# Transformer block: rotary latent attention and a routed eight-expert feed-forward layer

A Trainium2 kernel in raw Bass, and a series of changes to it. Each change is traced through the code, then its result is given.

The attention phase runs eight head pairs over four batches as 32 units of sixteen steps. In each step TensorE fills score tiles in three PSUM banks and ScalarE exponentiates them into four `probs` slots. VectorE and GpSimd share the low parts by `DVE_STEPS` and `POOL_STEPS`, and TensorE multiplies by the values two steps later. Between these, the `FEED` jobs of the next unit (projection, values, row maxima, their transposes) and the output jobs of the previous one pass through three further PSUM banks. Counting semaphores such as `aux_ready`, `aux_taken`, `lo_pool` and `lo_dve` order the engines, and a later phase routes the tokens through the experts.

## The inputs

The reference program's inputs, by name, type and shape:

~~~text
L0_attn_x: float32 [4, 1024, 128]
L0_attn_w_down_q: float32 [64, 128]
L0_attn_w_down_kv: float32 [64, 128]
L0_attn_w_up_q: float32 [1024, 64]
L0_attn_w_up_k: float32 [1024, 64]
L0_attn_w_up_v: float32 [1024, 64]
L0_attn_w_out: float32 [128, 1024]
L0_attn_ln_scale: float32 [128]
L0_attn_ln_bias: float32 [128]
L0_ffn_router_kernel_DE: float32 [128, 8]
L0_ffn_kernel_gating_EDF: float32 [8, 128, 256]
L0_ffn_kernel_up_EDF: float32 [8, 128, 256]
L0_ffn_kernel_down_EFD: float32 [8, 256, 128]
~~~

## The kernel

This version passes the check below. Parts that the changes do not touch are left out, as marked.

~~~python
from contextlib import ExitStack
from itertools import count
import numpy as np
import concourse.bass as bass
from concourse import mybir
F32 = mybir.dt.float32
F32R = mybir.dt.float32r
F16 = mybir.dt.float16
BF16 = mybir.dt.bfloat16
U32 = mybir.dt.uint32
ALU = mybir.AluOpType
ACT = mybir.ActivationFunctionType
AX = mybir.AxisListType.X
P = 128
B, S, D = 4, 1024, 128
H, DH = 16, 64
E, F = 8, 256
LN_EPS = 1e-5
ROPE_BASE = 10000.0
SCALE = 1.0 / 8.0
TILES = S // P
HALF = 512
CHUNKS = S // HALF
PAIRS = H // 2
STEPS = 16
FT = F // P
VW = 130
VLO = VW - DH
WBLOCKS = 5
LAST = PAIRS * B - 1
EXPERT_UNITS = CHUNKS * E
TURNS = EXPERT_UNITS * FT
ROUTE_TURNS = (22, 24, 25, 26, 27, 28, 29, 30)
SPLIT_LAG = 2
DOWN_LAG = 4
HALF_TILES = HALF // P
ROUTE = 17
FEED = ([("proj", a, c, swap) for a in range(2) for c in range(CHUNKS) for swap in range(2)]
        + [("value", 0, c, 0) for c in range(CHUNKS)]
        + [("max", 0, t, c) for t in range(TILES) for c in range(CHUNKS)]
        + [("max", 1, 0, c) for c in range(CHUNKS)] + [("turn", 0, 0, 0)]
        + [("max", 1, t, c) for t in range(1, TILES) for c in range(CHUNKS)] + [("turn", 1, 0, 0)])
NFEED = len(FEED)
FEED_AT = {job: n for n, job in enumerate(FEED)}
ATTN = [("attn", 0, c, 0) for c in range(CHUNKS)]
OUT = [("out", 0, c, 0) for c in range(CHUNKS)]
FEED_IN = {0: FEED[0:3], 1: FEED[3:6], 2: FEED[6:8], 3: FEED[8:10], 4: FEED[10:12], 5: FEED[12:16], 6: FEED[16:18],
           7: FEED[18:22], 8: FEED[22:24], 9: FEED[24:27], 10: FEED[27:30], 11: FEED[30:33], 12: FEED[33:36],
           13: FEED[36:39], 14: FEED[39:43], 15: FEED[43:44]}
FINISH_IN = {6: ATTN, 8: OUT}
SCORE_BANKS, JOB_BANKS = 3, 3
KEY_TILES = 2 * STEPS
WEIGHTS_STEP, WOUT_STEP = 4, 12
POOL_STEPS = (4, 6, 7, 8, 10, 11, 12, 14)
DVE_STEPS = tuple(s for s in range(STEPS) if s not in POOL_STEPS)
LAG = 2
def jobs_in(step, feeds, finishes):
    return (FINISH_IN.get(step, []) if finishes else []) + (FEED_IN.get(step, []) if feeds else [])
IN_ORDER = [job for step in range(STEPS) for job in jobs_in(step, True, True)]
BANK_OF = {job: n % JOB_BANKS for n, job in enumerate(IN_ORDER)}
def low_parts_done(step):
    own = POOL_STEPS if step % STEPS in POOL_STEPS else DVE_STEPS
    return own is POOL_STEPS, len(own) * (step // STEPS) + own.index(step % STEPS) + 1
def program(nc, x, w_pairs, w_out, w_down, ln_scale, ln_bias, router, w_gate, w_up, w_dn,
            rope_cos, rope_sin, identity, expert_rows, expert_ids, out):
    with ExitStack() as ctx:
        def sb(name, shape, dt=F32, where=ctx):
            return where.enter_context(nc.sbuf_tensor(name, shape, dt))
        def sem(name):
            return ctx.enter_context(nc.semaphore(name))
        psum = ctx.enter_context(nc.psum_tensor("psum", [P, 8, HALF], F32))
        score_ps = [psum[:, i] for i in range(SCORE_BANKS)]
        bank = [psum[:, SCORE_BANKS + i] for i in range(JOB_BANKS)]
        outacc = psum[:, 6:8]
        latent_ps = [psum[:, 2 * i:2 * i + 2] for i in range(2)]
        turn_ps = psum[:, 4:6]
        gate_ps = [psum[:, i] for i in range(2)]
        up_ps = [psum[:, 2 + i] for i in range(2)]
        wrow_ps = psum[:, 4]
        down_ps = psum[:, 5]
        side_ps = [psum[:, 6 + i] for i in range(2)]
        def flat(t):
            return t.rearrange("p a n -> p (a n)")
# ... lines 84 to 96 left out
            def sb1(name, shape, dt=F32):
                return sb(name, shape, dt, phase)
# ... lines 99 to 234 left out
        def batch_of(t, b):
            return t[:, bass.ds(b * TILES, TILES), :]
        def in_dram(t, b):
            return t[bass.ds(b, 1)].rearrange("b (t p) d -> p (b t) d", p=P)
        @block.sync
        def _(sp):
# ... lines 241 to 244 left out
            def load_weights(pair):
                sp.dma_start(w_raw[:], w_pairs[bass.ds(pair, 1)].rearrange("a p c n -> p (a c) n")).then_inc(raw_in, 16)
                sp.dma_start(wo_raw[:], w_out[bass.ds(pair, 1)].rearrange("a p n -> (a p) n")).then_inc(wo_in, 16)
            load_weights(0)
            def put(dst, src, h, signal):
                sp.dma_start(dst.bitcast(F32), src[h * DH:(h + 1) * DH, :].bitcast(F32)).then_inc(signal, 16)
            def feed(n, par, first):
# ... lines 252 to 260 left out
                for h in range(2):
# ... lines 262 to 264 left out
                    put(k_ones[h][0:DH, :], rot[1], h, score_in[h])
                    sp.wait_ge(aux_taken, n * NFEED + (FEED_AT[("turn", h, 0, 0)] + 1))
                    for part in range(2):
                        sp.dma_start(q_max[h][DH + part:DH + part + 1, :].bitcast(F32),
# ... lines 269 to 294 left out
        def _(pe):
            def free(n, m, before):
                if before in ATTN:
                    pe.wait_ge(out_taken, 4 * m + (ATTN.index(before) + 1))
                elif before in OUT:
                    pe.wait_ge(out_taken, 4 * m + (OUT.index(before) + 3))
                elif before is not None:
                    pe.wait_ge(aux_taken, n * NFEED + (FEED_AT[before] + 1))
            def feed_job(n, b, bank, which):
                kind, a, t, c = which
                if kind == "proj":
                    for w in (w_hi, w_lo):
                        mm = pe.matmul(bank, w[:, 2 * a + c, :], c_both[a][b][:, t * HALF:(t + 1) * HALF],
                                       start=w is w_hi, stop=w is w_lo)
                elif kind == "value":
                    for i in range(HALF // P):
                        for w in (w_hi, w_lo):
                            k0 = t * HALF + i * P
                            mm = pe.matmul(bank[:, i * P:(i + 1) * P], c_both[1][b][:, k0:k0 + P], w[:, 4, :],
                                           start=w is w_hi, stop=w is w_lo)
                elif kind == "max":
                    if which == ("max", 0, 0, 0):
                        pe.wait_ge(qk_hi_done, 2 * n + 2)
                    rows = slice(a * DH, (a + 1) * DH)
                    mm = pe.matmul(bank, qk_hi[0][rows, t * P:(t + 1) * P], qk_hi[1][rows, c * HALF:(c + 1) * HALF],
                                   start=True, stop=True)
                else:
                    pe.wait_ge(max_split, 2 * n + (a + 1))
                    mm = pe.transpose(bank[0:2 * TILES, 0:P], max_parts[a][:].bitcast(F32), ident[:])
                mm.then_inc(aux_ready, 1)
            def turn_attention(m, bank, c):
                pe.wait_ge(o_done, m * 4 + (3 + c))
                for t in range(HALF // P):
                    mm = pe.transpose(bank[:, t * P:(t + 1) * P], attn[:, c * (HALF // P) + t, :], ident[:])
                mm.then_inc(out_ready, 1)
            def project_out(m, bank, c):
                pe.wait_ge(out_taken, 4 * m + (c + 1))
                for k, (w, a) in enumerate(((wo_hi, aT_hi), (wo_lo, aT_hi), (wo_hi, aT_lo))):
                    mm = pe.matmul(bank, w[:], a[:, c * HALF:(c + 1) * HALF], start=k == 0, stop=k == 2)
                mm.then_inc(out_ready, 1)
            def score(g, par, s, i, first):
                h, qh, kp = s // 8, s % 8 // 4, s % 4
                tile = 2 * s + i
                at = tile % SCORE_BANKS
                if tile >= SCORE_BANKS:
                    pe.wait_ge(probs_done, g * KEY_TILES + (tile - SCORE_BANKS + 1))
                elif not first:
                    pe.wait_ge(probs_done, g * KEY_TILES - ((KEY_TILES - 1 - at) % SCORE_BANKS))
                if i == 0 and s % 8 == 0:
                    pe.wait_ge(both_in[h], 64 * g + 64)
                    pe.wait_ge(score_in[h], 32 * g + 32)
                    pe.wait_ge(rows_put[h], 32 * g + 32)
                k0 = (2 * kp + i) * P
                pe.matmul(score_ps[at], k_twice[par][h][:, k0:k0 + P],
                          q_both[par][h][:, qh * HALF:(qh + 1) * HALF], start=True, stop=False)
                mm = pe.matmul(score_ps[at], k_ones[h][:, k0:k0 + P],
                               q_max[h][:, qh * HALF:(qh + 1) * HALF], start=False, stop=True)
                mm.then_inc(scores_ready, 1)
            def values(g, par, s, i, first):
                t = s % STEPS
                h, kp = t // 8, t % 4
                pool, count = low_parts_done(s)
                if i == 0:
                    if s == 0:
                        pe.wait_ge(aux_taken, g * NFEED + (FEED_AT[("value", 0, 1, 0)] + 1))
                    if kp == 0 and not (first and s == 0):
                        pe.wait_ge(o_copied, g * 4 + s // 4)
                    pe.wait_ge(lo_pool if pool else lo_dve, g * 8 + count)
                high = probs[t % 4][:, i, :].bitcast(BF16).rearrange("p (n two) -> p n two", two=2)
                v = vsl[par][:, 2 * kp + i, h, :]
                for q in range(4):
                    acc = outacc[:, q // 2, q % 2 * VW:(q % 2 + 1) * VW]
                    opens = kp == 0 and i == 0 and q % 2 == 0
                    pe.matmul(acc, high[:, q * P:(q + 1) * P, 1], v, start=opens, stop=False, skip_group_check=True)
                    mm = pe.matmul(acc[:, 0:VLO], probs_lo[t % 4][:, i, q * P:(q + 1) * P], v[:, 0:VLO],
                                   start=False, stop=kp == 3 and i == 1, skip_group_check=True)
                if i == 1:
                    mm.then_inc(pv_done, 1)
            def attend(g, b, pair, feeds, finishes):
                par = b % 2
                in_bank = {BANK_OF[job]: (g, job) for job in FEED}
                for s in range(STEPS):
                    jobs = jobs_in(s, feeds, finishes)
                    for k in range(4):
                        if k < 2:
                            score(g, par, s, k, not finishes)
                        elif s >= LAG or finishes:
                            values(g, par if s >= LAG else 1 - par, s - LAG, k - 2, not finishes)
                        if k < len(jobs):
                            which, at = jobs[k], BANK_OF[jobs[k]]
                            free(in_bank[at][0], g - 1, in_bank[at][1])
                            if which in ATTN:
                                turn_attention(g - 1, bank[at], which[2])
                            elif which in OUT:
                                if which == OUT[0] and b == 1:
                                    pe.wait_ge(wo_done, pair + 1)
                                project_out(g - 1, bank[at], which[2])
                            else:
                                if which == FEED[0] and b == B - 1:
                                    pe.wait_ge(w_done, pair + 2)
                                feed_job(g + 1, (b + 1) % B, bank[at], which)
                            in_bank[at] = (g + 1, which)
            pe.wait_ge(consts_in, 16 * len(first_consts))
            pe.wait_ge(fills_done, 1)
            for b in range(B):
                pe.wait_ge(n_ready, b + 1)
                if b:
                    pe.wait_ge(h_done, b)
                for t in range(TILES):
                    mm = pe.transpose(flat(turn_ps)[:, t * P:(t + 1) * P], n_front[:, t, :], ident[:])
                mm.then_inc(n_turned, 1)
                pe.wait_ge(h_done, b + 1)
                if b:
                    pe.wait_ge(c_lo_done, 2 * b)
                for i in range(2):
                    for c in range(CHUNKS):
                        mm = pe.matmul(latent_ps[i][:, c, :], wd_sb[:, i * P:(i + 1) * P], hT[:, c * HALF:(c + 1) * HALF],
# ... lines 412 to 416 left out
            for which in FEED:
                at = BANK_OF[which]
                free(0, None, in_bank.get(at))
                feed_job(0, 0, bank[at], which)
                in_bank[at] = which
            attend(0, 0, 0, True, False)
            with pe.Fori(0, PAIRS - 1) as pair:
# ... lines 424 to 428 left out
            for s in range(STEPS, STEPS + LAG):
                for i in range(2):
                    values(LAST, (B - 1) % 2, s - LAG, i, False)
            free(None, LAST - 1, OUT[-1])
            for c in range(CHUNKS):
                turn_attention(LAST, bank[BANK_OF[ATTN[c]]], c)
            for c in range(CHUNKS):
                project_out(LAST, bank[BANK_OF[OUT[c]]], c)
            def turn_tokens(side, src, at, signal):
                for t in range(HALF_TILES):
                    mm = pe.transpose(side_ps[side][:, t * P:(t + 1) * P], src(at * HALF_TILES + t), ident[:])
                mm.then_inc(signal, 1)
            def channels(t):
                return o_now[:, t * P:(t + 1) * P]
            def normed(t):
                return z_sb[:, t, :]
            def expert_sums(t):
                return dT[:, t % HALF_TILES * P:(t % HALF_TILES + 1) * P]
            def router_logits(n):
                pe.wait_ge(z_copied, CHUNKS * n + CHUNKS)
                for t in range(TILES):
                    mm = pe.matmul(side_ps[0][:, t * E:(t + 1) * E], zT[:, t * P:(t + 1) * P], router_sb[:],
                                   start=True, stop=True)
                mm.then_inc(logits_ready, 1)
            def turn_routing(n):
                pe.wait_ge(route_dve, ROUTE * n + ROUTE)
                for c in range(CHUNKS):
                    for t in range(HALF_TILES):
                        mm = pe.transpose(side_ps[1 - c][0:2 * E, t * P:(t + 1) * P],
                                          w_both[:, c * HALF_TILES + t, :], ident[:])
                    mm.then_inc(w_turned, 1)
            def hidden(dst, w_hi, w_lo, e, ft, c):
                f0 = e * F + ft * P
                for k, (w, z) in enumerate(((w_hi, zT_hi), (w_lo, zT_hi), (w_hi, zT_lo))):
                    mm = pe.matmul(dst, w[:, f0:f0 + P], z[:, c * HALF:(c + 1) * HALF], start=k == 0, stop=k == 2)
                return mm
# ... lines 465 to 482 left out
            def expert_turns(b, first, front):
                n = b + 1
                for v in range(TURNS):
# ... lines 486 to 505 left out
                    if v == 6 and not first:
                        pe.wait_ge(res_done, CHUNKS * n + 2) if front else pe.wait_ge(wT_done, CHUNKS * b + 2)
                        pe.wait_ge(dT_done, CHUNKS * b)
                        turn_tokens(0, expert_sums, 1, d_turned)
# ... lines 510 to 520 left out
                    if v == 24:
                        pe.wait_ge(z_copied, CHUNKS * n + 2) if front else pe.wait_ge(wT_done, CHUNKS * b + 1)
                        pe.wait_ge(dT_done, CHUNKS * b + 1)
                        turn_tokens(1, expert_sums, 0, d_turned)
# ... lines 525 to 533 left out
            turn_tokens(1, normed, 1, z_turned)
            pe.wait_ge(econsts_in, 16 * len(expert_consts))
            router_logits(0)
            turn_routing(0)
            pe.wait_ge(rows_done, 1)
            pe.wait_ge(stage_lo, len(experts))
            expert_turns(0, True, True)
            with pe.Fori(0, B - 2) as i:
# ... lines 542 to 548 left out
        def _(act):
            def split_weights(pair):
                act.wait_ge(raw_in, 16 * pair + 16)
                act.activation(w_hi[:], w_raw[:], ACT.Copy).then_inc(w_hi_done, 1)
            def split_output(pair):
                act.wait_ge(wo_in, 16 * pair + 16)
                act.activation(wo_hi[:], wo_raw[:], ACT.Copy).then_inc(wo_hi_done, 1)
            def sdev_of(k, variances):
                act.wait_ge(ln_moments, k)
                act.activation(sdev[:], variances, ACT.Sqrt, bias=eps[:]).then_inc(ln_sdev, 1)
            def split_rotated(n, a, first):
                act.wait_ge(rope_sum, n * 4 + (2 * a + 2))
                if not first:
                    act.wait_ge(score_in[1], 32 * n)
                act.activation(qk_hi[a][:], rot[a][:], ACT.Copy).then_inc(qk_hi_done, 1)
            def split_values(n, par, c):
                which = ("value", 0, c, 0)
                tiles = HALF // P
                act.wait_ge(aux_ready, n * NFEED + (FEED_AT[which] + 1))
                act.activation(vsl[par][:, c * tiles:(c + 1) * tiles, :, 0:DH],
                               bank[BANK_OF[which]].rearrange("p (t h d) -> p t h d", h=2, d=DH),
                               ACT.Copy).then_inc(v_hi_done, 1)
            def split_attention(m, c):
                act.wait_ge(out_ready, 4 * m + (c + 1))
                act.activation(aT_hi[:, c * HALF:(c + 1) * HALF], bank[BANK_OF[ATTN[c]]], ACT.Copy).then_inc(aT_hi_done, 1)
            def exponent(g, s, i):
                tile = 2 * s + i
                act.wait_ge(scores_ready, g * KEY_TILES + (tile + 1))
                act.activation(probs[s % 4][:, i, :], score_ps[tile % SCORE_BANKS], ACT.Exp,
                               scale=SCALE).then_inc(probs_done, 1)
            def copy_out(g, s):
                act.wait_ge(pv_done, g * STEPS + (s + 1))
                act.activation(o_sb[s // 4 % 2][:].rearrange("p a q n -> p a (q n)"), outacc[:, :, 0:2 * VW],
                               ACT.Copy).then_inc(o_copied, 1)
# ... lines 583 to 592 left out
            def lagged(g, s, finishes):
                if s % 4 == 2 and (s >= 6 or finishes):
                    copy_out(g, s - 3)
                if s % 4 == 1 and (s >= 9 or finishes):
                    normalise(g, s - 6)
            def attend(g, b, pair, feeds, finishes, more=True):
                for s in range(STEPS):
                    lagged(g, s, finishes)
                    exponent(g, s, 0)
                    if finishes and s == 6:
                        split_attention(g - 1, 0)
                    if feeds and s == 3:
                        split_values(g + 1, 1 - b % 2, 0)
                    exponent(g, s, 1)
                    if finishes and s == 6:
                        split_attention(g - 1, 1)
                    if feeds and s == 3:
                        split_values(g + 1, 1 - b % 2, 1)
                    if feeds and s in (2, 3):
                        split_rotated(g + 1, s - 2, False)
                    if b == B - 2 and s == WEIGHTS_STEP and more:
                        act.wait_ge(aux_ready, (g + 1) * NFEED + (FEED_AT[("value", 0, 1, 0)] + 1))
                        split_weights(pair + 1)
                    if b == 0 and s == WOUT_STEP:
                        if finishes:
                            act.wait_ge(out_ready, 4 * g)
                        split_output(pair)
            act.wait_ge(fills_done, 1)
            split_weights(0)
            act.wait_ge(consts_in, 16 * len(first_consts))
            for b in range(B):
                if b:
# ... lines 625 to 652 left out
            def deviations(k, n):
                act.wait_ge(mv_done[k], n + 1)
                act.activation(ln_dev[k][:], ln_mv[k][:, :, 1], ACT.Sqrt, bias=eps[:]).then_inc(dev_done[k], 1)
            def copy_input(n, c):
                act.wait_ge(z_turned, CHUNKS * n + (c + 1))
                act.activation(zT[:, c * HALF:(c + 1) * HALF], side_ps[c], ACT.Copy).then_inc(z_copied, 1)
            def split_input(n, c):
                cols = slice(c * HALF, (c + 1) * HALF)
                act.wait_ge(z_copied, CHUNKS * n + 2)
                act.activation(zT_hi[:, cols], zT[:, cols], ACT.Copy).then_inc(z_hi_done, 1)
            def router_exp(n):
                act.wait_ge(route_dve, ROUTE * n + 2)
                act.activation(lexp[:], lg[:], ACT.Exp).then_inc(route_act, 1)
            def chosen_exp(n):
                act.wait_ge(route_dve, ROUTE * n + 7)
                act.activation(egap[:], gap[:], ACT.Exp).then_inc(route_act, 1)
            def copy_routing(n, c):
                act.wait_ge(w_turned, CHUNKS * n + (c + 1))
                act.activation(wT[:, c * HALF:(c + 1) * HALF], side_ps[1 - c][0:2 * E, :], ACT.Copy).then_inc(wT_done, 1)
            def copy_sums(count, chunks, alone=False):
                act.wait_ge(down_done, count)
                if not alone:
                    act.wait_ge(d_turned, chunks - 1)
                act.activation(dT[:], down_ps, ACT.Copy).then_inc(dT_done, 1)
# ... lines 677 to 685 left out
            def high(b, v, first=False):
                act.wait_ge(fuse_done, TURNS * b + (v + 1))
                if not (first and v < 4):
                    act.wait_ge(down_done, TURNS * b + (v - 3))
                act.activation(f_hi[v % 4][:], fuse[v % 4][:], ACT.Copy).then_inc(f_hi_done, 1)
            def copy_weights(b, u):
                act.wait_ge(wrow_ready, EXPERT_UNITS * b + (u + 1))
                act.activation(wrow_sb[u % 2][:], wrow_ps, ACT.Copy).then_inc(wrow_done, 1)
# ... lines 694 to 761 left out
        def _(dve):
# ... lines 763 to 770 left out
            def split_weights(pair):
                dve.wait_ge(w_hi_done, pair + 1)
                dve.tensor_tensor(w_lo[:], w_raw[:], w_hi[:], ALU.subtract).then_inc(w_done, 1)
            def split_output(pair):
                dve.wait_ge(wo_hi_done, pair + 1)
                dve.tensor_tensor(wo_lo[:], wo_raw[:], wo_hi[:], ALU.subtract).then_inc(wo_done, 1)
            spares = count()
            def standing():
                at = next(spares) % 16
                dve.memset(spare[:, at:at + 1], 0.0)
            def moments_of(k, src, into, inverse):
                standing()
# ... lines 783 to 793 left out
            def normalise(src, dst, means, inverse, tiles=range(TILES)):
                for t in tiles:
                    last = dve.tensor_scalar(dst[:, t, :], src[:, t, :], means[:, t, 0:1], inverse[:, t:t + 1],
                                             ALU.subtract, ALU.mult)
                return last
            def norm_twice(b):
# ... lines 800 to 803 left out
                moments_of(b + 1, tokens, means, inverse)
                dve.tensor_tensor(var_y[:], means[:, :, 1], inverse, ALU.mult).then_inc(ln_steps, 1)
                dve.wait_ge(ln_steps, 2 * b + 1)
                dve.tensor_tensor(var_y[:], var_y[:], inverse, ALU.mult).then_inc(ln_steps, 1)
                dve.wait_ge(y_sdev, b + 1)
                dve.reciprocal(rstd_y[:], sdev_y[:]).then_inc(ln_y_inverse, 1)
                dve.wait_ge(ln_y_inverse, 2 * b + 1)
                dve.tensor_tensor(rstd_y[:], rstd_y[:], inverse, ALU.mult).then_inc(ln_y_inverse, 1)
                dve.wait_ge(ln_y_inverse, 2 * b + 2)
                if b:
                    dve.wait_ge(n_turned, b)
                normalise(tokens, n_front, means, rstd_y).then_inc(n_ready, 1)
            def feed_job(n, par, which, first):
                at = FEED_AT[which]
                kind, a, t, c = which
                src = bank[BANK_OF[which]]
                if kind != "value":
                    dve.wait_ge(aux_ready, n * NFEED + (at + 1))
                if kind == "proj":
                    k = 2 * a + t
                    cols = slice(t * HALF, (t + 1) * HALF)
                    if c == 0:
                        if k == 2 and not first:
                            dve.wait_ge(score_in[1], 32 * n)
                        dve.tensor_tensor(rot[a][:, cols], src, cos_sb[:, cols], ALU.mult).then_inc(aux_taken, 1)
                    else:
                        if k >= 2:
                            dve.wait_ge(rope_sum, n * 4 + (k - 1))
                        dve.tensor_tensor(t_sin[k % 2][:], src, sin_sb[:, cols], ALU.mult).then_inc(aux_taken, 1)
                elif kind == "value":
                    tiles = slice(t * (HALF // P), (t + 1) * (HALF // P))
                    dve.wait_ge(v_hi_done, CHUNKS * n + (t + 1))
                    dve.tensor_tensor(vsl[par][:, tiles, :, VLO:VW], src.rearrange("p (t h d) -> p t h d", h=2, d=DH),
                                      vsl[par][:, tiles, :, 0:DH], ALU.subtract).then_inc(aux_taken, 1)
                elif kind == "max":
                    dve.tensor_reduce(row_max[a][:, c, t:t + 1], src, AX, ALU.max).then_inc(aux_taken, 1)
                    if t == TILES - 1 and c == CHUNKS - 1:
                        dve.wait_ge(aux_taken, n * NFEED + (at + 1))
                        dve.tensor_tensor(max_all[a][:], row_max[a][:, 0, :], row_max[a][:, 1, :],
                                          ALU.max).then_inc(max_whole, 1)
                        dve.wait_ge(max_whole, 2 * n + (a + 1))
                        dve.tensor_scalar(max_parts[a][:, 0:TILES], max_all[a][:], -1.0, None, ALU.mult).then_inc(max_hi, 1)
                        dve.wait_ge(max_hi, 2 * n + (a + 1))
                        dve.scalar_tensor_tensor(out=max_parts[a][:, TILES:2 * TILES], in0=max_all[a][:], scalar=-1.0,
                                                 in1=max_parts[a][:, 0:TILES], op0=ALU.mult,
                                                 op1=ALU.subtract).then_inc(max_split, 1)
                else:
                    dve.tensor_copy(max_turned[a][:], src[0:2 * TILES, 0:P]).then_inc(aux_taken, 1)
            def split_attention(m, c):
                cols = slice(c * HALF, (c + 1) * HALF)
                dve.wait_ge(aT_hi_done, CHUNKS * m + (c + 1))
                dve.tensor_tensor(aT_lo[:, cols], bank[BANK_OF[ATTN[c]]], aT_hi[:, cols], ALU.subtract).then_inc(out_taken, 1)
            def add_projected(m, b, c):
                total = oacc[:, b, c * HALF:(c + 1) * HALF]
                dve.wait_ge(out_ready, 4 * m + (c + 3))
                dve.tensor_tensor(total, bank[BANK_OF[OUT[c]]], total, ALU.add).then_inc(out_taken, 1)
            def low(g, s):
                dve.wait_ge(probs_done, g * KEY_TILES + (2 * s + 2))
                p = probs[s % 4][:].rearrange("p a n -> p (a n)")
                dve.tensor_tensor(probs_lo[s % 4][:].rearrange("p a n -> p (a n)"), p,
                                  p.bitcast(BF16).rearrange("p (n two) -> p n two", two=2)[:, :, 1],
                                  ALU.subtract).then_inc(lo_dve, 1)
            def lagged(g, s, finishes):
                if (s >= 1 or finishes) and s <= STEPS and (s - 1) % STEPS in DVE_STEPS:
                    low(g, s - 1)
                if s % 4 == 3 and (s >= 7 or finishes):
                    half = (s - 4) // 4
                    dve.wait_ge(o_copied, g * 4 + (half + 1))
                    sums = o_sb[half % 2][:].rearrange("p a q n -> p (a q) n")[:, :, DH]
                    dve.reciprocal(o_rden[half % 2][:], sums).then_inc(o_recip, 1)
            def attend(g, b, pair, feeds, finishes, more=True):
                for s in range(STEPS):
                    lagged(g, s, finishes)
                    for which in jobs_in(s, feeds, finishes):
                        if which in ATTN:
                            split_attention(g - 1, which[2])
                        elif which in OUT:
                            add_projected(g - 1, (b - 1) % B, which[2])
                        else:
                            feed_job(g + 1, 1 - b % 2, which, False)
                    if b == B - 2 and s == WEIGHTS_STEP and more:
                        split_weights(pair + 1)
                    if b == 0 and s == WOUT_STEP:
                        split_output(pair)
            split_weights(0)
            dve.wait_ge(consts_in, 16 * len(first_consts))
            for b in range(B + 1):
                if b < B:
                    norm_twice(b)
                if b:
                    for i in range(2):
                        dve.wait_ge(c_hi_done, 2 * (b - 1) + (i + 1))
                        c = c_both[i][b - 1][DH:P, :]
                        dve.tensor_tensor(c, flat(latent_ps[i])[DH:P, :], c, ALU.subtract).then_inc(c_lo_done, 1)
            for which in FEED:
                feed_job(0, 0, which, True)
            attend(0, 0, 0, True, False)
            with dve.Fori(0, PAIRS - 1) as pair:
                for b in range(1, B):
                    attend(pair * B + b, b, pair, True, True)
                attend(pair * B + B, 0, pair + 1, True, True)
            for b in range(1, B):
                attend(LAST - (B - 1 - b), b, PAIRS - 1, b < B - 1, True, False)
            for s in (STEPS, STEPS + 3):
                lagged(LAST, s, True)
            for c in range(CHUNKS):
                split_attention(LAST, c)
            for c in range(CHUNKS):
                add_projected(LAST, B - 1, c)
            def move_projected(n):
                dve.tensor_copy(o_now[:], oacc[:, bass.ds(n, 1), :].rearrange("p a n -> p (a n)")).then_inc(o_moved, 1)
            def attention_residual(n, half):
                normalise(batch_of(x_all, n), y_sb, batch_of(moments_x, n), rstd_x[:, bass.ds(n * TILES, TILES)],
                          half_of(half)).then_inc(y_done, 1)
            def add_residual(n, c):
                tiles = slice(c * HALF_TILES, (c + 1) * HALF_TILES)
                dve.wait_ge(y_done, CHUNKS * n + (c + 1))
                dve.wait_ge(o_turned, CHUNKS * n + (c + 1))
                dve.tensor_tensor(res_sb[:, tiles, :], side_ps[1 - c].rearrange("p (t d) -> p t d", d=D), y_sb[:, tiles, :],
                                  ALU.add).then_inc(res_done, 1)
            def statistics(k, n, src, half):
                if k == 2 or k == 0 and not half:
                    standing()
                for t in range(half * HALF_TILES, (half + 1) * HALF_TILES):
                    last = dve.bn_stats(ln_st[k][:, t, :], src[:, t, :])
                if half:
                    last.then_inc(st_done[k], 1)
            def means_of(k, n):
                dve.wait_ge(st_done[k], n + 1)
                standing()
                for t in range(TILES):
                    last = dve.bn_aggr(ln_mv[k][:, t, :], ln_st[k][:, t, :])
                last.then_inc(mv_done[k], 1)
            def inverses(k, n):
                dve.wait_ge(dev_done[k], n + 1)
                dve.reciprocal(ln_inv[k][:], ln_dev[k][:]).then_inc(inv_done[k], 1)
            def output_shift(n):
                dve.wait_ge(inv_done[2], 2 * n + 1)
                dve.scalar_tensor_tensor(out=out_shift[:], in0=ln_mv[2][:, :, 0], scalar=-1.0, in1=ln_inv[2][:],
                                         op0=ALU.mult, op1=ALU.mult).then_inc(inv_done[2], 1)
            def half_of(half):
                return range(half * HALF_TILES, (half + 1) * HALF_TILES)
            def normalise_attention(n, half):
                if not half:
                    dve.wait_ge(inv_done[0], n + 1)
                normalise(res_sb, n1_sb, ln_mv[0], ln_inv[0], half_of(half)).then_inc(n1_done, 1)
            def add_tokens(n):
                x1 = batch_of(x_all, n)
                dve.wait_ge(n1_done, 2 * n + 2)
                dve.tensor_tensor(x1, x1, n1_sb[:], ALU.add).then_inc(x1_done, 1)
                dve.wait_ge(x1_done, n + 1)
            def normalise_input(n, half):
                if not half:
                    dve.wait_ge(inv_done[1], n + 1)
                normalise(batch_of(x_all, n), z_sb, ln_mv[1], ln_inv[1], half_of(half)).then_inc(z_done, 1)
            def low_input(n, c):
                cols = slice(c * HALF, (c + 1) * HALF)
                dve.wait_ge(z_hi_done, CHUNKS * n + (c + 1))
                dve.tensor_tensor(zT_lo[:, cols], zT[:, cols], zT_hi[:, cols], ALU.subtract).then_inc(z_lo_done, 1)
            def over(t):
                return t.unsqueeze(2).to_broadcast([P, TILES, E])
            def route(n, part):
                def step(ins, k):
                    ins.then_inc(route_dve, 1)
                    dve.wait_ge(route_dve, ROUTE * n + k)
# ... lines 969 to 1006 left out
            def low_hidden(b, v):
                dve.wait_ge(f_hi_done, TURNS * b + (v + 1))
                dve.tensor_tensor(f_lo[v % 4][:], fuse[v % 4][:], f_hi[v % 4][:], ALU.subtract).then_inc(f_lo_done, 1)
            def take_sums(c, side, chunks):
                dve.wait_ge(d_turned, chunks)
                dve.tensor_copy(moe_sb[:, c * HALF_TILES:(c + 1) * HALF_TILES, :].rearrange("p t d -> p (t d)"),
                                side_ps[side]).then_inc(d_taken, 1)
            def expert_turns(b, first, front):
                n = b + 1
                for v in range(TURNS):
                    dve.wait_ge(up_ready, TURNS * b + (v + 1))
                    dve.wait_ge(actw_done, TURNS * b + (v + 1))
                    if not first or v >= 4:
                        dve.wait_ge(f_lo_done, TURNS * b + (v - 3))
                    dve.tensor_tensor(fuse[v % 4][:], up_ps[v % 2], actw_sb[v % 2][:], ALU.mult).then_inc(fuse_done, 1)
                    if not first or v >= SPLIT_LAG:
                        low_hidden(b, v - SPLIT_LAG)
# ... lines 1024 to 1094 left out
            for half in range(CHUNKS):
                normalise_input(0, half)
            dve.wait_ge(econsts_in, 16 * len(expert_consts))
            dve.tensor_copy(rows_r[:], rows_in[:]).then_inc(rows_done, 1)
            low_input(0, 0)
# ... lines 1100 to 1114 left out
        @block.gpsimd
        def _(pool):
            def rope_add(n, at):
                a, t = at // 2, at % 2
                pool.wait_ge(aux_taken, n * NFEED + (FEED_AT[("proj", a, t, 1)] + 1))
                part = rot[a][:, t * HALF:(t + 1) * HALF]
                pool.tensor_tensor(part, part, t_sin[at % 2][:], ALU.add).then_inc(rope_sum, 1)
            def low_rotated(n, a):
                pool.wait_ge(qk_hi_done, 2 * n + (a + 1))
                pool.tensor_tensor(rot[a][:], rot[a][:], qk_hi[a][:].bitcast(F32), ALU.subtract).then_inc(qk_lo_done, 1)
            def low(g, s):
                pool.wait_ge(probs_done, g * KEY_TILES + (2 * s + 2))
                p = probs[s % 4][:].rearrange("p a n -> p (a n)")
                pool.tensor_tensor(probs_lo[s % 4][:].rearrange("p a n -> p (a n)"), p,
                                   p.bitcast(BF16).rearrange("p (n two) -> p n two", two=2)[:, :, 1],
                                   ALU.subtract).then_inc(lo_pool, 1)
            def add_parts(g, s):
                half = (s - 4) // 4
                pool.wait_ge(o_copied, g * 4 + (half + 1))
                sums = o_sb[half % 2][:].rearrange("p a q n -> p (a q) n")
                pool.tensor_tensor(o_sum[half % 2][:], sums[:, :, 0:DH], sums[:, :, VLO:VW], ALU.add).then_inc(o_added, 1)
            def attend(g, feeds, finishes):
                for s in range(STEPS):
                    if s % 4 == 3 and (s >= 7 or finishes):
                        add_parts(g, s)
                    if s - 1 in POOL_STEPS:
                        low(g, s - 1)
                    for at in {0: (0,), 1: (1, 2), 2: (3,)}.get(s, ()) if feeds else ():
                        rope_add(g + 1, at)
                    if feeds and s in (3, 4):
                        low_rotated(g + 1, s - 3)
# ... lines 1146 to 1156 left out
            for k, (_, hi, lo) in enumerate(experts):
                pool.wait_ge(stage_hi, k + 1)
                pool.tensor_tensor(lo[:], stage[k], hi[:].bitcast(F32), ALU.subtract).then_inc(stage_lo, 1)
            def add_output(n):
                x1 = batch_of(x_all, n)
                pool.tensor_tensor(x1, x1, nf_sb[:], ALU.add).then_inc(result_done, 1)
            def expert_turns(b, first):
                for v in range(TURNS):
                    if v == 22 and not first:
                        pool.wait_ge(nf_done, b)
                    pool.wait_ge(act_done, TURNS * b + (v + 1))
                    pool.wait_ge(wrow_done, EXPERT_UNITS * b + (v // FT + 1))
                    if not first or v >= 2:
                        pool.wait_ge(fuse_done, TURNS * b + (v - 1))
                    pool.tensor_tensor(actw_sb[v % 2][:], act_sb[v % 2][:], wrow_sb[v // FT % 2][:],
                                       ALU.mult).then_inc(actw_done, 1)
                    if v == 22 and not first:
                        add_output(b - 1)
# ... lines 1175 to 1177 left out
            expert_turns(B - 1, False)
            pool.wait_ge(nf_done, B)
            add_output(B - 1)
def rope_tables():
# ... lines 1182 to 1187 left out
    return (np.ascontiguousarray(np.tile(cos, (1, 2)).T.astype(np.float32)),
            np.ascontiguousarray(np.tile(sin, (1, 2)).T.astype(np.float32)))
def kernel(**inputs):
# ... lines 1191 to 1194 left out
    def rows_twice(w):
        return np.concatenate([w.T, w.T], axis=0)
    def swapped(w):
        return w.reshape(H * DH // 2, 2, DH)[:, ::-1].reshape(H * DH, DH)
# ... lines 1199 to 1220 left out
    for name, value in arrays.items():
        fed[f"{name}_dram"] = np.ascontiguousarray(value)
        args[name] = nc.dram_tensor(f"{name}_dram", value.shape, _mybir.dt.from_np(value.dtype), kind="ExternalInput").ap()
    out = nc.dram_tensor("out_dram", (B, S, D), _mybir.dt.float32, kind="ExternalOutput").ap()
# ... lines 1225 to 1228 left out
~~~

## The check

Each version is built for the chip and then run in the instruction-level simulator with its race detector on. The run must end, and the outputs must be finite and agree with the reference within bounds. A version can fail by a data race (a PSUM bank conflict among them), a semaphore race, a deadlock, NaN or inf, wrong values, a read of memory that it has not written, or a refusal by the build. The simulator fills memory that was never written with NaN and refuses most reads of bytes that still belong to an earlier tile.

## Change 1, to the kernel above

~~~diff
--- before.py
+++ after.py
@@ -51,7 +51,7 @@
 SCORE_BANKS, JOB_BANKS = 3, 3
 KEY_TILES = 2 * STEPS
 WEIGHTS_STEP, WOUT_STEP = 4, 12
-POOL_STEPS = (4, 6, 7, 8, 10, 11, 12, 14)
+POOL_STEPS = (4, 5, 7, 8, 9, 11, 12, 13, 15)
 DVE_STEPS = tuple(s for s in range(STEPS) if s not in POOL_STEPS)
 LAG = 2
 def jobs_in(step, feeds, finishes):
@@ -359,7 +359,7 @@
                         pe.wait_ge(aux_taken, g * NFEED + (FEED_AT[("value", 0, 1, 0)] + 1))
                     if kp == 0 and not (first and s == 0):
                         pe.wait_ge(o_copied, g * 4 + s // 4)
-                    pe.wait_ge(lo_pool if pool else lo_dve, g * 8 + count)
+                    pe.wait_ge(lo_pool if pool else lo_dve, g * len(POOL_STEPS if pool else DVE_STEPS) + count)
                 high = probs[t % 4][:, i, :].bitcast(BF16).rearrange("p (n two) -> p n two", two=2)
                 v = vsl[par][:, 2 * kp + i, h, :]
                 for q in range(4):
~~~

The change gives POOL_STEPS nine steps and DVE_STEPS seven, and makes the wait in `values` multiply `g` by the length of the list concerned. Two things are to be checked: whether the test `s - 1 in POOL_STEPS` in GpSimd's `attend` reaches every listed step, and whether the new wait count agrees with `low_parts_done` for every `s`, negative ones included.

In GpSimd's `attend`, s - 1 runs from -1 to 14. Steps 4, 5, 7, 8, 9, 11, 12 and 13 are found in `POOL_STEPS`; 15 never is, because -1 is not taken modulo `STEPS`. VectorE does take the modulo, but 15 is not in `DVE_STEPS`. So `lo_pool` gains 8 per unit and nobody splits step 15.

In unit 1 the first wait, for s = -2, is on `lo_dve`: 7 + (7 * (-1) + 7) = 7, and unit 0 made seven. The next, for s = -1, is on `lo_pool`: 9 + (9 * (-1) + 9) = 9 against 8. The ninth increment is `low(1, 4)`, at GpSimd's s = 5.

Ahead of it, at s = 1, stands `rope_add(2, 2)`, which waits on `aux_taken` for ("proj", 1, 0, 1), that is `FEED[5]`. VectorE takes that job only after TensorE raises `aux_ready` for it. TensorE issues it at k = 2 of step 1, after the blocked `values` call. The circle is closed.

Verdict: it deadlocks.

Result: the version deadlocked.

~~~text
DeadlockException: Deadlock detected!
simulate(): machine quiescent with 23 timeline(s) still parked — deadlock:
  core 0 I-1100: parked on DeviceAcquire { device: Engine { engine: PE, component: WAIT_STAGE }, role: OTHER, parts: DeviceParts { mask: 65535, mode: 0 } }
  core 0 I-1100: parked on SemWait { wait: SyncWait { sync_type: semaphore, id: 145, ant_name: Some("lo_pool"), wait_mode: sem_ge_reg, wait_value: None, wait_reg: Some("PE_tmp_1097") }, receive_overhead_ns: 29 }
  core 0 I-1101: parked on DeviceAcquire { device: Engine { engine: PE, component: WAIT_STAGE }, role: OTHER, parts: DeviceParts { mask: 65535, mode: 0 } }
  core 0 I-1102: parked on DeviceAcquire { device: Engine { engine: PE, component: WAIT_STAGE }, role: OTHER, parts: DeviceParts { mask: 65535, mode: 0 } }
[cut]
~~~

## Change 2, to the kernel above

~~~diff
--- before.py
+++ after.py
@@ -38,9 +38,10 @@
 FEED = ([("proj", a, c, swap) for a in range(2) for c in range(CHUNKS) for swap in range(2)]
         + [("value", 0, c, 0) for c in range(CHUNKS)]
         + [("max", 0, t, c) for t in range(TILES) for c in range(CHUNKS)]
-        + [("max", 1, 0, c) for c in range(CHUNKS)] + [("turn", 0, 0, 0)]
-        + [("max", 1, t, c) for t in range(1, TILES) for c in range(CHUNKS)] + [("turn", 1, 0, 0)])
+        + [("max", 1, t, c) for t in range(2) for c in range(CHUNKS)] + [("turn", 0, 0, 0)]
+        + [("max", 1, t, c) for t in range(2, TILES) for c in range(CHUNKS)] + [("turn", 1, 0, 0)])
 NFEED = len(FEED)
+LAST_MAX = [("max", a, TILES - 1, CHUNKS - 1) for a in range(2)]
 FEED_AT = {job: n for n, job in enumerate(FEED)}
 ATTN = [("attn", 0, c, 0) for c in range(CHUNKS)]
 OUT = [("out", 0, c, 0) for c in range(CHUNKS)]
@@ -359,7 +360,7 @@
                         pe.wait_ge(aux_taken, g * NFEED + (FEED_AT[("value", 0, 1, 0)] + 1))
                     if kp == 0 and not (first and s == 0):
                         pe.wait_ge(o_copied, g * 4 + s // 4)
-                    pe.wait_ge(lo_pool if pool else lo_dve, g * 8 + count)
+                    pe.wait_ge(lo_pool if pool else lo_dve, g * len(POOL_STEPS if pool else DVE_STEPS) + count)
                 high = probs[t % 4][:, i, :].bitcast(BF16).rearrange("p (n two) -> p n two", two=2)
                 v = vsl[par][:, 2 * kp + i, h, :]
                 for q in range(4):
@@ -837,18 +838,19 @@
                                       vsl[par][:, tiles, :, 0:DH], ALU.subtract).then_inc(aux_taken, 1)
                 elif kind == "max":
                     dve.tensor_reduce(row_max[a][:, c, t:t + 1], src, AX, ALU.max).then_inc(aux_taken, 1)
-                    if t == TILES - 1 and c == CHUNKS - 1:
-                        dve.wait_ge(aux_taken, n * NFEED + (at + 1))
-                        dve.tensor_tensor(max_all[a][:], row_max[a][:, 0, :], row_max[a][:, 1, :],
-                                          ALU.max).then_inc(max_whole, 1)
-                        dve.wait_ge(max_whole, 2 * n + (a + 1))
-                        dve.tensor_scalar(max_parts[a][:, 0:TILES], max_all[a][:], -1.0, None, ALU.mult).then_inc(max_hi, 1)
-                        dve.wait_ge(max_hi, 2 * n + (a + 1))
-                        dve.scalar_tensor_tensor(out=max_parts[a][:, TILES:2 * TILES], in0=max_all[a][:], scalar=-1.0,
-                                                 in1=max_parts[a][:, 0:TILES], op0=ALU.mult,
-                                                 op1=ALU.subtract).then_inc(max_split, 1)
                 else:
                     dve.tensor_copy(max_turned[a][:], src[0:2 * TILES, 0:P]).then_inc(aux_taken, 1)
+            def negate_maxima(n, a, step):
+                if step == 0:
+                    dve.wait_ge(aux_taken, n * NFEED + (FEED_AT[LAST_MAX[a]] + 1))
+                    dve.tensor_tensor(max_all[a][:], row_max[a][:, 0, :], row_max[a][:, 1, :], ALU.max).then_inc(max_whole, 1)
+                elif step == 1:
+                    dve.wait_ge(max_whole, 2 * n + (a + 1))
+                    dve.tensor_scalar(max_parts[a][:, 0:TILES], max_all[a][:], -1.0, None, ALU.mult).then_inc(max_hi, 1)
+                else:
+                    dve.wait_ge(max_hi, 2 * n + (a + 1))
+                    dve.scalar_tensor_tensor(out=max_parts[a][:, TILES:2 * TILES], in0=max_all[a][:], scalar=-1.0,
+                                             in1=max_parts[a][:, 0:TILES], op0=ALU.mult, op1=ALU.subtract).then_inc(max_split, 1)
             def split_attention(m, c):
                 cols = slice(c * HALF, (c + 1) * HALF)
                 dve.wait_ge(aT_hi_done, CHUNKS * m + (c + 1))
@@ -873,7 +875,12 @@
                     dve.reciprocal(o_rden[half % 2][:], sums).then_inc(o_recip, 1)
             def attend(g, b, pair, feeds, finishes, more=True):
                 for s in range(STEPS):
+                    if feeds and s == 15:
+                        negate_maxima(g + 1, 1, 0)
                     lagged(g, s, finishes)
+                    if feeds and s == 15:
+                        negate_maxima(g + 1, 1, 1)
+                        negate_maxima(g + 1, 1, 2)
                     for which in jobs_in(s, feeds, finishes):
                         if which in ATTN:
                             split_attention(g - 1, which[2])
@@ -881,6 +888,9 @@
                             add_projected(g - 1, (b - 1) % B, which[2])
                         else:
                             feed_job(g + 1, 1 - b % 2, which, False)
+                            after = FEED_AT[which] - FEED_AT[LAST_MAX[0]]
+                            if 1 <= after <= 3:
+                                negate_maxima(g + 1, 0, after - 1)
                     if b == B - 2 and s == WEIGHTS_STEP and more:
                         split_weights(pair + 1)
                     if b == 0 and s == WOUT_STEP:
@@ -897,6 +907,9 @@
                         dve.tensor_tensor(c, flat(latent_ps[i])[DH:P, :], c, ALU.subtract).then_inc(c_lo_done, 1)
             for which in FEED:
                 feed_job(0, 0, which, True)
+                if which in LAST_MAX:
+                    for step in range(3):
+                        negate_maxima(0, LAST_MAX.index(which), step)
             attend(0, 0, 0, True, False)
             with dve.Fori(0, PAIRS - 1) as pair:
                 for b in range(1, B):
~~~

The change reorders FEED, splits the negation of the maxima into three `negate_maxima` steps placed between other VectorE work, and derives the `values` wait from list lengths. Two things are to be checked: whether all three steps for each half run after its LAST_MAX reduction and before its `turn` job, and whether every FEED_AT wait names the right job in the new order.

In the new `FEED`, `LAST_MAX[0]` is job 25, turn 0 is 30, `LAST_MAX[1]` is 42 and turn 1 is 43. Inside `attend`, `after` is 1, 2 and 3 at jobs 26, 27 and 28, in steps 9 and 10; job 30 comes in step 11. Job 42 ends step 14, and the calls at s == 15 precede job 43. The `lagged` among them waits only for `o_copied` of the values of step 11, which TensorE issued in step 13. Unit 0 runs all three steps right after jobs 25 and 42. Half 0 always precedes half 1, so `max_split` reaches 2n + 1, then 2n + 2, as the turns await.

`FEED_AT` and `BANK_OF` are built from the reordered list. `aux_taken` rises once per job on VectorE, whose queue the Trainium skill's page "PSUM — Partial Sum Buffer" calls strict FIFO. Thus n * 44 + 26 covers all sixteen reductions of half 0, and SP's turn waits become n * 44 + 31 and + 44. Both step lists have eight entries, so the `values` wait stays right.

Verdict: it passes the check.

Result: the version passed the check.

## Change 3, on top of change 2

~~~diff
--- before.py
+++ after.py
@@ -48,6 +48,7 @@
 FEED_IN = {0: FEED[0:3], 1: FEED[3:6], 2: FEED[6:8], 3: FEED[8:10], 4: FEED[10:12], 5: FEED[12:16], 6: FEED[16:18],
            7: FEED[18:22], 8: FEED[22:24], 9: FEED[24:27], 10: FEED[27:30], 11: FEED[30:33], 12: FEED[33:36],
            13: FEED[36:39], 14: FEED[39:43], 15: FEED[43:44]}
+JOB_PLACES = {0: (), 1: (3,), 2: (1, 3), 3: (1, 2, 3), 4: (0, 1, 2, 3)}
 FINISH_IN = {6: ATTN, 8: OUT}
 SCORE_BANKS, JOB_BANKS = 3, 3
 KEY_TILES = 2 * STEPS
@@ -360,7 +361,7 @@
                         pe.wait_ge(aux_taken, g * NFEED + (FEED_AT[("value", 0, 1, 0)] + 1))
                     if kp == 0 and not (first and s == 0):
                         pe.wait_ge(o_copied, g * 4 + s // 4)
-                    pe.wait_ge(lo_pool if pool else lo_dve, g * len(POOL_STEPS if pool else DVE_STEPS) + count)
+                    pe.wait_ge(lo_pool if pool else lo_dve, g * 8 + count)
                 high = probs[t % 4][:, i, :].bitcast(BF16).rearrange("p (n two) -> p n two", two=2)
                 v = vsl[par][:, 2 * kp + i, h, :]
                 for q in range(4):
@@ -376,13 +377,15 @@
                 in_bank = {BANK_OF[job]: (g, job) for job in FEED}
                 for s in range(STEPS):
                     jobs = jobs_in(s, feeds, finishes)
+                    places = JOB_PLACES[len(jobs)]
                     for k in range(4):
                         if k < 2:
                             score(g, par, s, k, not finishes)
                         elif s >= LAG or finishes:
                             values(g, par if s >= LAG else 1 - par, s - LAG, k - 2, not finishes)
-                        if k < len(jobs):
-                            which, at = jobs[k], BANK_OF[jobs[k]]
+                        if k in places:
+                            which = jobs[places.index(k)]
+                            at = BANK_OF[which]
                             free(in_bank[at][0], g - 1, in_bank[at][1])
                             if which in ATTN:
                                 turn_attention(g - 1, bank[at], which[2])
~~~

The change spreads the jobs of each TensorE step over the places in JOB_PLACES and writes the wait in `values` with a literal 8 again. Two things are to be checked: whether every job is still issued once, in order, with no `score` or `values` wait depending on a job now behind it, and whether `g * 8 + count` matches `lo_pool` and `lo_dve`.

`jobs_in` yields zero to four jobs, and each key of `JOB_PLACES` holds that many ascending places. `jobs[places.index(k)]` therefore issues each job once, in list order, within its own step.

In step s, the later `score` waits until `exponent(g, s - 1, 0)` has read tile 2s - 2; in step 0 it waits until `exponent(g - 1, 15, 1)` has read tile 31 of the unit before. ScalarE's splits ahead of these calls need jobs of step s - 2 or earlier. `values` for s - 2 waits for `low(g, s - 2)`, which VectorE or GpSimd issues in its step s - 1 ahead of that step's jobs. Its `o_copied` wait at kp == 0 needs `copy_out(g, s - 3)`, whose values TensorE issued in step s - 1. None of these needs a job of step s. In step 3, `FEED[8]` at k = 1 follows the last `score`, and neither `score` of that step waits for an `exponent` behind ScalarE's `split_values`.

Both step lists have eight entries. GpSimd issues eight `low` calls per unit, its last for step 14. VectorE issues seven, then step 15 as `low(g, -1)` at s = 0 of the next unit. For s = -2 and -1, `count` is -8 + 8 = 0, so 8g names exactly those.

Verdict: it passes the check.

Result: the version passed the check.
